# A change to a kernel

A Trainium2 kernel in raw Bass. Each change is traced through the code before it is run; then its result is given, and at the end why.

## The inputs

The reference program's inputs, by name, type and shape:

~~~text
L0_attn_x: float32 [2, 1024, 128]
L0_attn_Wq: float32 [128, 128]
L0_attn_bq: float32 [128]
L0_attn_Wk: float32 [128, 128]
L0_attn_bk: float32 [128]
L0_attn_Wv: float32 [128, 128]
L0_attn_bv: float32 [128]
L0_ffn_router_w: float32 [8, 128]
L0_ffn_w1: float32 [8, 128, 512]
L0_ffn_b1: float32 [8, 512]
L0_ffn_w2: float32 [8, 512, 128]
L0_ffn_b2: float32 [8, 128]
L0_c: float32 [2, 128]
L0_wmod: float32 [128, 768]
L1_attn_Wq: float32 [128, 1024]
L1_attn_Wk: float32 [128, 1024]
L1_attn_Wv: float32 [128, 1024]
L1_attn_Wo: float32 [1024, 128]
L1_attn_rel_emb: float32 [32, 16]
L1_ffn_wi: float32 [512, 128]
L1_ffn_bi: float32 [512]
L1_ffn_wo: float32 [128, 512]
L1_ffn_bo: float32 [128]
L1_ffn_lora_A: float32 [8, 16, 128]
L1_ffn_lora_B: float32 [8, 512, 16]
L1_ffn_gate_w: float32 [8, 128]
L1_ffn_gate_b: float32 [8]
L1_c: float32 [2, 128]
L1_wmod: float32 [128, 768]
~~~

## The kernel

This version passes the check below. Parts that the changes do not touch are left out, as marked.

~~~python
from contextlib import ExitStack
import numpy as np
import concourse.bass as bass
from concourse import mybir
F32 = mybir.dt.float32
F32R = mybir.dt.float32r
BF16 = mybir.dt.bfloat16
U32 = mybir.dt.uint32
ALU = mybir.AluOpType
ACT = mybir.ActivationFunctionType
AX = mybir.AxisListType
P = 128
B, S, D = 2, 1024, 128
TB = S // P
NT = B * TB
E = 8
F = 512
FC = F // P
N = B * S
CAP = -(-3 * N // (2 * E))
CT = CAP // P
H, DK = 16, 64
PAIRS = H // 2
R = 16
BUCKETS = 32
EPS = 1e-5
QK_SCALE = float(D) ** -0.5
NEG = -3.0e38
VEC = 2048
STRIP = S + (TB - 1) * P
CK = 512
STEPS = 4 * TB
UNIT = 2 * TB
ROWS = 64
def rel_one_hot():
    hot = np.zeros((BUCKETS, VEC), np.float32)
    for col in range(VEC - 1):
        rel = col - (S - 1)
        n = abs(rel)
        if n < 8:
            bucket = n
        else:
            bucket = min(8 + (n * n // 64).bit_length() - 1, 15)
        hot[bucket + (16 if rel > 0 else 0), col] = 1.0
    return hot
def build(nc, rel_hot, L0_attn_x, L0_attn_Wq, L0_attn_bq, L0_attn_Wk, L0_attn_bk, L0_attn_Wv, L0_attn_bv,
# ... lines 47 to 50 left out
    with ExitStack() as ctx:
        ctx.enter_context(nc.allow_non_contiguous_dma(reason="small weight rearrangements"))
        def sb(name, shape, dt=F32):
            return ctx.enter_context(nc.sbuf_tensor(name, shape, dt))
        def ps(name, cols):
            return ctx.enter_context(nc.psum_tensor(name, [P, cols], F32))
        def sem(name):
            return ctx.enter_context(nc.semaphore(name))
        slots_in = nc.dram_tensor("slots_in", (E * CAP + N, D), F32, kind="Internal").ap()
        slots_out = nc.dram_tensor("slots_out", (E * CAP, D), F32, kind="Internal").ap()
        bias_vec = nc.dram_tensor("bias_vec", (H, VEC), F32, kind="Internal")
        x = sb("x", [P, NT, D])
        hT = sb("hT", [P, N])
        ident = sb("ident", [P, P])
        mod = sb("mod", [P, 2, B, 4, D])
        modc = sb("modc", [P, 2, 4, B])
        bst = sb("bst", [P, NT, 6])
        mv = sb("mv", [P, NT, 2])
# ... lines 69 to 71 left out
        QS = sb("QS", [P, 2, 2, S], F32R)
        KS = sb("KS", [P, 2, 2, 2, S], F32R)
        stage = sb("stage", [P, 4, CK], F32R)
        V1 = sb("V1", [P, 2, TB, P])
        wpair = sb("wpair", [P, 3, P])
# ... lines 77 to 83 left out
        st = sb("st", [P, 8, NT])
        iota8 = st[:, 1, 0:E]
        ctxT = arena[:, :].rearrange("p (a n) -> p a n", a=PAIRS)
        def part(region, at, n):
            return region[:, at:at + n]
# ... lines 89 to 94 left out
        before = part(arena, 15876, 64).bitcast(BF16)
# ... lines 96 to 98 left out
        slot_g = part(arena, 16088, NT).bitcast(U32)
# ... lines 100 to 117 left out
        tmp1, tmp2 = tmp[:, 0:NT, :], tmp[:, NT:2 * NT, :]
# ... lines 119 to 130 left out
        SC = [ps("SC0", 2 * 512), ps("SC1", 2 * 512)]
        PT = [ps("PTA", 512), ps("PTB", 512)]
        CX = ps("CX", 512)
        MI = ps("MI", 512)
        CX0 = [CX[:, 0:P], MI[:, 0:P]]
        four = [PT[0][:, :], PT[1][:, :], CX[:, :], MI[:, :]]
        four_sc = [SC[0][:, 0:512], SC[0][:, 512:1024], SC[1][:, 0:512], SC[1][:, 512:1024]]
        sems = {}
        def ev(name):
            if name not in sems:
                sems[name] = ctx.enter_context(nc.semaphore("s_" + name))
            return sems[name]
        C_B1, C_BQ, C_BK, C_BI, C_C, C_RW, C_GW, NROWS = 0, 32, 33, 34, 38, 42, 50, 58
        WI, LA, WO, LB = 0, 4, 5, 9
        def bc_rows(ap, n):
            return ap.unsqueeze(2).to_broadcast([ap.shape[0], ap.shape[1], n])
        def bc_tiles(ap, n):
            return ap.unsqueeze(1).to_broadcast([ap.shape[0], n, ap.shape[1]])
        def tiles(b):
            return slice(b * TB, (b + 1) * TB)
        fills0 = [(kind, b, half) for b in range(B) for kind in "qkv" for half in range(2)]
        def out_of(f):
            mine = [g for g in range(f + 1) if (fills0[g][0] == "v") == (fills0[f][0] == "v")]
            return ("v0_out" if fills0[f][0] == "v" else "qk0_out"), len(mine)
        def load_strips(sp, copy, p):
            sp.dma_start(strips[:, copy, :, :],
                         bass.AP(bias_vec, p * (2 * VEC), [[1, P], [VEC, 2], [1, STRIP]])).then_inc(ev("strips%d" % copy), 16)
        def load_weights(sp, p):
            for n, w in enumerate((L1_attn_Wq, L1_attn_Wk, L1_attn_Wv)):
                sp.dma_start(wpair[:, n, :], w[:, bass.ts(p, P)]).then_inc(ev("ld_pair"), 16)
        def stack_half(sp, u, half):
            b, n = (u % 2, u) if isinstance(u, int) else (u[1], 2 * u[0] + u[1])
            for k in range(2):
                sp.wait_ge(ev("low_out"), 4 * n + 2 * half + k + 1)
                at = slice(half * 512, half * 512 + 512)
                for hd in range(2):
                    mine = slice(hd * DK, hd * DK + DK)
                    for part_ in range(2):
                        src = stage[mine, 2 * k + part_, :].bitcast(F32)
                        if k == 0:
                            sp.dma_start(QS[part_ * DK:part_ * DK + DK, b, hd, at].bitcast(F32), src).then_inc(ev("stacked_q"), 16)
                        else:
                            for copy in range(2):
                                sp.dma_start(KS[copy * DK:copy * DK + DK, b, hd, part_, at].bitcast(F32), src).then_inc(ev("stacked_k"), 16)
        def pair_dma(sp, p, last=False):
            sp.wait_ge(ev("scores"), STEPS * p)
            for half in range(2):
                stack_half(sp, (p, 1), half)
            if last:
                return
            sp.wait_ge(ev("proj_full"), 12 * p + 12)
            load_weights(sp, p + 1)
            sp.wait_ge(ev("nmax_done"), STEPS * p + UNIT)
            load_strips(sp, 0, p + 1)
            for half in range(2):
                stack_half(sp, (p + 1, 0), half)
            sp.wait_ge(ev("nmax_done"), STEPS * p + STEPS)
            load_strips(sp, 1, p + 1)
        chunks = [("q", 0), ("k", 0), ("q", 1), ("k", 1), ("v", 0), ("v", 1)]
        def has_chunk(i, last):
            return i < STEPS and i % 2 == 0 and i % UNIT < 12 and not (last and i >= UNIT)
        def act_chunk(act, u, c):
            b, n = (u % 2, u) if isinstance(u, int) else (u[1], 2 * u[0] + u[1])
            kind, q = chunks[c]
            act.wait_ge(ev("proj_full"), 6 * n + c + 1)
            if kind == "v":
                act.copy(V1[:, b, 4 * q:4 * q + 4, :].rearrange("p t d -> p (t d)"), MI[:, :]).then_inc(ev("high_out"), 1)
                return
            k = 0 if kind == "q" else 2
            if not (isinstance(u, int) and u == 0 and q == 0):
                act.wait_ge(ev("stacked_" + kind), (64 if kind == "q" else 128) * (2 * n + q))
            act.mul(stage[:, k, :], MI[:, :], -1.0 if kind == "q" else 1.0).then_inc(ev("high_out"), 1)
        def act_step(act, p, i, first=False, last=False):
            n = STEPS * p + i
            G = STEPS // 2
            if i % 2 == 0 and not (first and i < 4) and i < STEPS + 4:
                g = i // 2 - 2
                act.wait_ge(ev("r_full"), G * p + g + 1)
                if not (first and g < 2):
                    act.wait_ge(ev("ctx_out"), G * p + g - 1)
                act.copy(Rsb[:, g % 2, :], MI[:, 0:P]).then_inc(ev("r_out"), 1)
            if not (first and i < 2) and i < STEPS + 2:
                j = (i - 2) % STEPS
                act.wait_ge(ev("ptA_full"), n - 1)
                if not (first and i < 6):
                    act.wait_ge(ev("pv_done"), G * p + (i - 2) // 2 - 1)
                act.copy(probsT[:, (j // 2) % 2, j % 2, 0:4, :].rearrange("p k q -> p (k q)"),
                         PT[0][:, :]).then_inc(ev("ptA_out"), 1)
            if i < STEPS:
                act.wait_ge(ev("nmax_done"), n + 1)
                if not (first and i < 2):
                    act.wait_ge(ev("ptB_full"), n - 1)
                act.activation(probs[:, i % 2, :], SC[i % 2][:, :], ACT.Exp, bias=nmax[:, i % 4:i % 4 + 1],
                               scale=-1.0, accum_out=rsum[:, i % 4:i % 4 + 1]).then_inc(ev("exp_done"), 1)
            if has_chunk(i, last):
                act_chunk(act, (p + i // UNIT, (i // UNIT + 1) % 2), i % UNIT // 2)
        def pair_act(act, p, first=False, last=False):
            for i in range(STEPS):
                act_step(act, p, i, first, last)
        def dve_chunk(dve, u, c):
            n = u if isinstance(u, int) else 2 * u[0] + u[1]
            kind, q = chunks[c]
            if kind == "v":
                return
            k = 0 if kind == "q" else 2
            dve.wait_ge(ev("high_out"), 6 * n + c + 1)
            dve.scalar_tensor_tensor(out=stage[:, k + 1, :], in0=MI[:, :], scalar=-1.0 if kind == "q" else 1.0,
                                     in1=stage[:, k, :].bitcast(F32), op0=ALU.mult, op1=ALU.subtract).then_inc(ev("low_out"), 1)
        def dve_step(dve, p, i, first=False, last=False):
            n = STEPS * p + i
            if i % 2 == 0 and not (first and i < 6):
                g = i // 2 - 3
                dve.wait_ge(ev("r_out"), STEPS // 2 * p + g + 1)
                dve.wait_ge(ev("pv_done"), STEPS // 2 * p + g + 1)
                gg = g % (STEPS // 2)
                pair = p if g >= 0 else p - 1
                dve.tensor_tensor(arena[:, bass.ds(pair * N + gg * P, P)],
                                  bass.AP(CX, P - 1, [[512, P], [-1, P]]),
                                  bass.AP(Rsb, (g % 2) * P + P - 1, [[2 * P, P], [-1, P]]), ALU.mult).then_inc(ev("ctx_out"), 1)
            if i < STEPS:
                b, qt, hd = i // UNIT, (i % UNIT) // 2, i % 2
                dve.wait_ge(ev("scores"), n + 1)
                if i % UNIT == 0:
                    dve.wait_ge(ev("strips%d" % b), 16 * (p + 1) if isinstance(p, int) else p * 16 + 16)
                at = (TB - 1 - qt) * P
                dve.sem_inc(ev("minimum_started"), 1)
                dve.tensor_tensor_reduce(SC[hd][:, :], SC[hd][:, :], strips[:, b, hd, at:at + S], 1.0, 3.4e38,
                                         ALU.add, ALU.min, nmax[:, i % 4:i % 4 + 1]).then_inc(ev("nmax_done"), 1)
            if not (first and i < 2) and i < STEPS + 2:
                j = (i - 2) % STEPS
                dve.wait_ge(ev("ptB_full"), n - 1)
                if not (first and i < 6):
                    dve.wait_ge(ev("pv_done"), STEPS // 2 * p + (i - 2) // 2 - 1)
                dve.tensor_copy(probsT[:, (j // 2) % 2, j % 2, 4:8, :].rearrange("p k q -> p (k q)"),
                                PT[1][:, :]).then_inc(ev("ptB_out"), 1)
            if has_chunk(i, last):
                dve_chunk(dve, (p + i // UNIT, (i // UNIT + 1) % 2), i % UNIT // 2)
            if i % 2 == 0 and not (first and i < 2) and i < STEPS + 2:
                j = (i - 2) % 4
                dve.wait_ge(ev("exp_done"), n)
                if not (first and i < 6):
                    dve.wait_ge(ev("r_full"), STEPS // 2 * p + i // 2 - 2)
                dve.reciprocal(rinv[:, j:j + 2], rsum[:, j:j + 2]).then_inc(ev("rinv_small"), 1)
                dve.wait_ge(ev("rinv_small"), STEPS // 2 * p + i // 2)
                dve.tensor_copy(rwide[:, j // 2, :, :], rinv[:, j:j + 2].unsqueeze(2).to_broadcast([P, 2, DK])).then_inc(ev("rinv_done"), 1)
        def pair_dve(dve, p, first=False, last=False):
            for i in range(STEPS):
                dve_step(dve, p, i, first, last)
        def pe_chunk(pe, u, c):
            b, n = (u % 2, u) if isinstance(u, int) else (u[1], 2 * u[0] + u[1])
            kind, q = chunks[c]
            if c == 0 and b == 0:
                pe.wait_ge(ev("ld_pair"), (u[0] if not isinstance(u, int) else 0) * 48 + 48)
            if c >= 1 and chunks[c - 1][0] != "v":
                pe.wait_ge(ev("low_out"), 4 * n + c)
            elif not (isinstance(u, int) and u == 0 and c == 0):
                pe.wait_ge(ev("high_out"), 6 * n + c)
            at = b * S + q * CK
            if kind == "v":
                for t in range(4):
                    ins = pe.matmul(MI[:, t * P:(t + 1) * P], hT[:, at + t * P:at + (t + 1) * P], wpair[:, 2, :],
                                    start=True, stop=True)
            else:
                rhs = hT[:, at:at + CK]
                if kind == "q":
                    rhs = bass.AP(hT, at + P - 1, [[N, P], [P, CK // P], [-1, P]])
                ins = pe.matmul(MI[:, :], wpair[:, "qk".index(kind), :], rhs, start=True, stop=True)
            ins.then_inc(ev("proj_full"), 1)
        def pe_step(pe, p, i, first=False, last=False):
            n = STEPS * p + i
            G = STEPS // 2
            if i < STEPS:
                b, qt, hd = i // UNIT, (i % UNIT) // 2, i % 2
                if i % UNIT == 0:
                    pe.wait_ge(ev("stacked_q"), p * 256 + 128 * (b + 1))
                    pe.wait_ge(ev("stacked_k"), p * 512 + 256 * (b + 1))
                if not (first and i < 2):
                    pe.wait_ge(ev("exp_done"), n - 1)
                lhs = QS[:, b, hd, qt * P:(qt + 1) * P]
                for k in range(2):
                    for part_ in range(2):
                        ins = pe.matmul(SC[hd][:, k * 512:(k + 1) * 512], lhs, KS[:, b, hd, part_, k * 512:(k + 1) * 512],
                                        start=(part_ == 0), stop=(part_ == 1))
                ins.then_inc(ev("scores"), 1)
            if not (first and i < 2) and i < STEPS + 2:
                j = (i - 2) % STEPS
                pe.wait_ge(ev("exp_done"), n - 1)
                for half in range(2):
                    if not (first and i < 3):
                        pe.wait_ge(ev("ptA_out" if half == 0 else "ptB_out"), n - 2)
                    for t in range(4):
                        ins = pe.transpose(PT[half][:, t * P:(t + 1) * P],
                                           probs[:, j % 2, (4 * half + t) * P:(4 * half + t + 1) * P], ident[:, :])
                    ins.then_inc(ev("ptA_full" if half == 0 else "ptB_full"), 1)
            if has_chunk(i, last):
                if not (first and i < 4):
                    pe.wait_ge(ev("r_out"), G * p + i // 2 - 1)
                pe_chunk(pe, (p + i // UNIT, (i // UNIT + 1) % 2), i % UNIT // 2)
            if not (first and i < 4):
                g, half = i // 2 - 2, i % 2
                gg = g % G
                vb = gg // TB
                pe.wait_ge(ev("ptA_out" if half == 0 else "ptB_out"), STEPS * p + 2 * g + 2)
                if half == 0 and not (first and g < 1):
                    pe.wait_ge(ev("ctx_out"), G * p + g)
                for t in range(4 * half, 4 * half + 4):
                    for hd in range(2):
                        ins = pe.matmul(CX[hd * DK:(hd + 1) * DK, 0:P],
                                        V1[:, vb, t, hd * DK:(hd + 1) * DK], probsT[:, gg % 2, hd, t, :],
                                        start=(t == 0), stop=(t == TB - 1))
                if half == 1:
                    ins.then_inc(ev("pv_done"), 1)
            if i % 2 == 1 and not (first and i < 3) and i < STEPS + 3:
                g = (i - 3) // 2
                pe.wait_ge(ev("rinv_done"), G * p + g + 1)
                if has_chunk((i - 1) % STEPS if i < STEPS else STEPS, last):
                    c, n6 = (i % UNIT) // 2, 2 * p + i // UNIT + 1
                    if c < 4:
                        pe.wait_ge(ev("low_out"), 4 * n6 + c + 1)
                    else:
                        pe.wait_ge(ev("high_out"), 6 * n6 + c + 1)
                if not (first and g < 1):
                    pe.wait_ge(ev("r_out"), G * p + g)
                pe.transpose(MI[:, 0:P], rwide[:, g % 2, :, :].rearrange("p h d -> p (h d)"),
                             ident[:, :]).then_inc(ev("r_full"), 1)
        def pair_pe(pe, p, first=False, last=False):
            for i in range(STEPS):
                pe_step(pe, p, i, first, last)
        block = ctx.enter_context(nc.Block())
        @block.sync
        def _(sp):
            sp.dma_start(rows[C_B1:C_B1 + 32, :], L0_ffn_b1.rearrange("e (c f) -> (e c) f", c=FC)).then_inc(ev("ld_rows"), 16)
            sp.dma_start(rows[C_BQ:C_BQ + 1, :], L0_attn_bq.unsqueeze(0)).then_inc(ev("ld_rows"), 16)
            sp.dma_start(rows[C_BK:C_BK + 1, :], L0_attn_bk.unsqueeze(0)).then_inc(ev("ld_rows"), 16)
            sp.dma_start(rows[C_BI:C_BI + FC, :], L1_ffn_bi.rearrange("(c f) -> c f", c=FC)).then_inc(ev("ld_rows"), 16)
            sp.dma_start(rows[C_C:C_C + 2, :], L0_c).then_inc(ev("ld_rows"), 16)
            sp.dma_start(rows[C_C + 2:C_C + 4, :], L1_c).then_inc(ev("ld_rows"), 16)
            sp.dma_start(rows[C_RW:C_RW + E, :], L0_ffn_router_w).then_inc(ev("ld_rows"), 16)
            sp.dma_start(rows[C_GW:C_GW + E, :], L1_ffn_gate_w).then_inc(ev("ld_rows"), 16)
            for b in range(B):
                sp.dma_start(x[:, tiles(b), :], L0_attn_x[b].rearrange("(t p) d -> p t d", p=P)).then_inc(ev("ld_x%d" % b), 16)
            sp.dma_start(wmod[0], L0_wmod).then_inc(ev("ld_wmod"), 16)
            for n, w in enumerate((L0_attn_Wq, L0_attn_Wk, L0_attn_Wv)):
                sp.dma_start(w0raw[:, n, :], w).then_inc(ev("ld_w0"), 16)
            sp.dma_start(bvb, L0_attn_bv.unsqueeze(0).to_broadcast([P, D])).then_inc(ev("ld_bv"), 16)
            sp.dma_start(hot_sb, rel_hot).then_inc(ev("ld_rel"), 16)
            sp.dma_start(rel_sb, L1_attn_rel_emb).then_inc(ev("ld_rel"), 16)
            sp.dma_start(wmod[1], L1_wmod).then_inc(ev("ld_wmod1"), 16)
            sp.dma_start(w1, L0_ffn_w1.rearrange("e d f -> d e f")).then_inc(ev("ld_w1"), 16)
            sp.dma_start(w2, L0_ffn_w2.rearrange("e (c f) d -> f e c d", c=FC)).then_inc(ev("ld_w2"), 16)
            sp.dma_start(b2b, L0_ffn_b2.unsqueeze(0).to_broadcast([P, E, D])).then_inc(ev("ld_b2"), 16)
            sp.wait_ge(ev("zeros"), 1)
            sp.dma_start(slots_in[0:E * CAP, :].rearrange("(p r) d -> p (r d)", p=P), zero_rows).then_inc(ev("slots_zeroed"), 16)
            sp.wait_ge(ev("vec_ready"), 4)
            sp.dma_start(bias_vec.ap(), vec_sb).then_inc(ev("vec_stored"), 16)
            sp.wait_ge(ev("vec_stored"), 16)
            load_weights(sp, 0)
            sp.wait_ge(ev("pv0"), NT)
            sp.wait_ge(ev("scores0"), NT)
            load_strips(sp, 0, 0)
            load_strips(sp, 1, 0)
            sp.wait_ge(ev("scattered"), 16 * NT)
            sp.dma_start(slot_rows, slots_in[0:E * CAP, :].rearrange("(t p) d -> p t d", p=P)).then_inc(ev("slots_loaded"), 16)
            for e in range(E):
                sp.wait_ge(ev("expert_out"), e + 1)
                sp.dma_start(slots_out[e * CAP:(e + 1) * CAP, :].rearrange("(t p) d -> p t d", p=P),
                             slot_rows[:, e * CT:(e + 1) * CT, :]).then_inc(ev("slots_stored"), 16)
            for half in range(2):
                stack_half(sp, 0, half)
            pair_dma(sp, 0)
            with sp.Fori(1, PAIRS - 1) as p:
                pair_dma(sp, p)
            pair_dma(sp, PAIRS - 1, last=True)
            sp.wait_ge(ev("nmax_done"), STEPS * PAIRS)
            sp.dma_start(woall, L1_attn_Wo.rearrange("(a p) d -> p a d", p=P)).then_inc(ev("ld_wo"), 16)
            sp.dma_start(raw[:, WI:WI + FC, :], L1_ffn_wi.rearrange("(c p) d -> p c d", p=P)).then_inc(ev("ld_ffn"), 16)
            sp.dma_start(raw[:, LA, :], L1_ffn_lora_A.rearrange("e r d -> (e r) d")).then_inc(ev("ld_ffn"), 16)
            sp.dma_start(raw[:, WO:WO + FC, :], L1_ffn_wo.rearrange("d (c f) -> d c f", c=FC)).then_inc(ev("ld_ffn"), 16)
            for c in range(FC):
                sp.dma_start(raw[:, LB + c, :].rearrange("f (e r) -> f e r", e=E),
                             L1_ffn_lora_B[:, c * P:(c + 1) * P, :].rearrange("e f r -> f e r")).then_inc(ev("ld_ffn"), 16)
            sp.dma_start(bob, L1_ffn_bo.unsqueeze(0).to_broadcast([P, D])).then_inc(ev("ld_ffn"), 16)
            sp.dma_start(gbb, L1_ffn_gate_b.unsqueeze(0).to_broadcast([P, E])).then_inc(ev("ld_ffn"), 16)
            for k in range(4):
                sp.wait_ge(ev("y_ready"), k + 1)
                sp.dma_start(out[k // 2, (k % 2) * 512:(k % 2) * 512 + 512, :].rearrange("(t p) d -> p t d", p=P),
                             x[:, 4 * k:4 * k + 4, :]).then_inc(ev("stored"), 16)
            sp.wait_ge(ev("stored"), 64)
            sp.wait_ge(ev("slots_stored"), 16 * E)
            sp.wait_ge(ev("slots_zeroed"), 16)
        @block.gpsimd
        def _(pool):
            steps = [0]
            def link(ins):
                steps[0] += 1
                ins.then_inc(ev("pool_step"), 1)
                pool.wait_ge(ev("pool_step"), steps[0])
            link(pool.memset(ident[:, :], 0.0))
            pool.affine_select(out=ident[:, :], in_=ident[:, :], compare_op=ALU.not_equal, fill=1.0, base=0,
                               pattern=[[-1, P]], channel_multiplier=1).then_inc(ev("consts"), 1)
            link(pool.memset(before, 1.0))
            pool.affine_select(out=before, in_=before, compare_op=ALU.is_gt, fill=0.0, base=0,
                               pattern=[[1, P]], channel_multiplier=-1).then_inc(ev("consts"), 1)
            link(pool.memset(causal, 0.0))
            pool.affine_select(out=causal, in_=causal, compare_op=ALU.is_ge, fill=NEG, base=0,
                               pattern=[[-1, P]], channel_multiplier=1).then_inc(ev("consts"), 1)
            pool.memset(hot1b[:, 0, :], 0.0).then_inc(ev("consts"), 1)
            pool.memset(ones, 1.0).then_inc(ev("consts"), 1)
            pool.iota(iota8, [[1, E]], base=-E, channel_multiplier=0,
                      allow_small_or_imprecise_dtypes=True).then_inc(ev("consts"), 1)
            pool.iota(iota_n, [[P, NT]], base=E * CAP, channel_multiplier=1,
                      allow_small_or_imprecise_dtypes=True).then_inc(ev("consts"), 1)
            pool.iota(iota_c, [[CAP, E]], base=0, channel_multiplier=0,
                      allow_small_or_imprecise_dtypes=True).then_inc(ev("consts"), 1)
            pool.memset(zero_rows, 0.0).then_inc(ev("zeros"), 1)
            for b in range(B):
                pool.wait_ge(ev("h_ready"), 4 + 2 * b + 2)
                link(pool.tensor_tensor(tmp2[:, tiles(b), :], h[:, tiles(b), :], bc_tiles(mod[:, 0, b, 2, :], TB), ALU.mult))
                link(pool.tensor_tensor(tmp2[:, tiles(b), :], tmp2[:, tiles(b), :], bc_tiles(mod[:, 0, b, 1, :], TB), ALU.add))
            pool.wait_ge(ev("slots_zeroed"), 16)
            pool.wait_ge(ev("slot_numbers"), 1)
            for t in range(NT):
                pool.indirect_dma_start(slots_in, bass.IndirectOffsetOnAxis(ap=slot_s[:, t:t + 1], axis=0),
                                        tmp2[:, t, :], None).then_inc(ev("scattered"), 16)
            pool.wait_ge(ev("slots_stored"), 16 * E)
            for t in range(NT):
                pool.indirect_dma_start(tmp1[:, t, :], None, slots_out,
                                        bass.IndirectOffsetOnAxis(ap=slot_g[:, t:t + 1], axis=0)).then_inc(ev("gathered%d" % (t // TB)), 16)
        @block.scalar
        def _(act):
            act.wait_ge(ev("rows_turned"), 1)
            act.copy(cols[:, 0:NROWS], MI[:, 0:NROWS]).then_inc(ev("cols_ready"), 1)
            act.wait_ge(ev("cols_ready"), 1)
            act.activation(siluT, cols[:, C_C:C_C + 4], ACT.Exp, scale=-1.0).then_inc(ev("silu_exp"), 1)
            act.wait_ge(ev("w0_turned"), 1)
            act.copy(w0T.rearrange("p w d -> p (w d)"), SC[0][:, 0:384]).then_inc(ev("w0T_ready"), 1)
            for k in range(4):
                act.wait_ge(ev("mod_full"), k + 1)
                act.copy(mod[:, k // 2, k % 2, :, :].rearrange("p m d -> p (m d)"), four_sc[k]).then_inc(ev("mod_copied"), 1)
            def norm_roots(n, batches=(0, 1)):
                for b in batches:
                    act.wait_ge(ev("var_ready"), 2 * n + b + 1)
                    act.activation(st[:, 3, tiles(b)], st[:, 2, tiles(b)], ACT.Sqrt).then_inc(ev("root_ready"), 1)
            def norm_out(n, batches=(0, 1)):
                layer, m = n // 2, 2 * (n % 2)
                if n == 0:
                    act.wait_ge(ev("modc_ready"), 2)
                for k in [2 * b + half for b in batches for half in range(2)]:
                    act.wait_ge(ev("h_turned"), 4 * n + k + 1)
                    act.activation(hT[:, k * 512:(k + 1) * 512], four_sc[k], ACT.Identity,
                                   scale=modc[:, layer, m + 1, k // 2:k // 2 + 1],
                                   bias=modc[:, layer, m, k // 2:k // 2 + 1]).then_inc(ev("hT_ready"), 1)
            def norm(n):
                norm_roots(n)
                norm_out(n)
# ... lines 486 to 547 left out
            for k in range(4):
                act.wait_ge(ev("low_full"), k + 1)
                if k >= 1:
                    act.wait_ge(ev("masked"), 2 * k)
                act.copy(lowrank, MI[:, :]).then_inc(ev("low_ready"), 1)
                for j in range(2):
                    for c in range(FC):
# ... lines 555 to 561 left out
        def _(dve):
            steps = [0]
            def link(ins):
                steps[0] += 1
                ins.then_inc(ev("dve_step"), 1)
                dve.wait_ge(ev("dve_step"), steps[0])
            tt, ts, red = dve.tensor_tensor, dve.tensor_scalar, dve.tensor_reduce
            dve.wait_ge(ev("silu_exp"), 1)
            link(ts(siluT, siluT, 1.0, None, ALU.add))
            link(dve.reciprocal(siluT, siluT))
            tt(siluT, siluT, cols[:, C_C:C_C + 4], ALU.mult).then_inc(ev("silu_ready"), 1)
            def norm_stats(n, batches=(0, 1)):
                for b in batches:
                    if n == 0:
                        dve.wait_ge(ev("ld_x%d" % b), 16)
                    for t in range(b * TB, b * TB + TB):
                        ins = dve.bn_stats(bst[:, t, :], x[:, t, :])
                    link(ins)
                    for t in range(b * TB, b * TB + TB):
                        ins = dve.bn_aggr(mv[:, t, :], bst[:, t, :])
                    link(ins)
                    ts(st[:, 2, tiles(b)], mv[:, tiles(b), 1], EPS, None, ALU.add).then_inc(ev("var_ready"), 1)
            def norm_rows(n, batches=(0, 1)):
                for b in batches:
                    dve.wait_ge(ev("var_ready"), 2 * n + b + 1)
                    dve.wait_ge(ev("root_ready"), 2 * n + b + 1)
                    root, var = st[:, 3, tiles(b)], st[:, 2, tiles(b)]
                    link(dve.reciprocal(st[:, 4, tiles(b)], root))
                    link(tt(st[:, 4, tiles(b)], st[:, 4, tiles(b)], var, ALU.mult))
                    link(tt(st[:, 4, tiles(b)], st[:, 4, tiles(b)], root, ALU.add))
                    link(ts(st[:, 4, tiles(b)], st[:, 4, tiles(b)], 0.5, None, ALU.mult))
                    link(dve.reciprocal(st[:, 5, tiles(b)], st[:, 4, tiles(b)]))
                    for t in range(b * TB, b * TB + TB):
                        ins = ts(h[:, t, :], x[:, t, :], mv[:, t, 0:1], st[:, 5, t:t + 1], ALU.subtract, ALU.mult)
                        if t % 4 == 3:
                            ins.then_inc(ev("h_ready"), 1)
            def norm(n):
                norm_stats(n)
                norm_rows(n)
# ... lines 601 to 603 left out
            dve.tensor_copy(modc[:, :, 0:4:2, :], view[:, :, 0:4:2, :]).then_inc(ev("modc_ready"), 1)
            ts(modc[:, :, 1:4:2, :], view[:, :, 1:4:2, :], 1.0, None, ALU.add).then_inc(ev("modc_ready"), 1)
            dve.wait_ge(ev("mod_copied"), 4)
            ts(g_pos, gates, 0.0, None, ALU.is_ge)
# ... lines 608 to 664 left out
            def first_max(best, hot):
                link(red(best, rt[:, 0, :, :], AX.X, ALU.max))
                link(tt(rt[:, 1, :, :], rt[:, 0, :, :], bc_rows(best, E), ALU.is_equal))
                link(tt(rt[:, 1, :, :], rt[:, 1, :, :], bc_tiles(iota8, NT), ALU.mult))
                link(red(st[:, 6, :], rt[:, 1, :, :], AX.X, ALU.min))
                link(tt(hot, bc_tiles(iota8, NT), bc_rows(st[:, 6, :], E), ALU.is_equal))
# ... lines 671 to 684 left out
            link(ts(st[:, 4, :], st[:, 4, :], float(CAP - 1), None, ALU.min))
            tt(slot_g, st[:, 4, :], st[:, 5, :], ALU.add).then_inc(ev("slot_numbers"), 1)
            for k in range(1, 6, 2):
                dve.wait_ge(ev("slots_turned"), k + 1)
                dve.tensor_copy(slotT[:, k * 512:(k + 1) * 512], four[k % 4]).then_inc(ev("slotT_dve"), 1)
            dve.wait_ge(ev("ld_b2"), 16)
            for e in range(E):
                dve.wait_ge(ev("expert_full"), e + 1)
                tt(slot_rows[:, e * CT:(e + 1) * CT, :], PT[e % 2][:, 0:CAP].rearrange("p (t d) -> p t d", d=D),
                   bc_tiles(b2b[:, e, :], CT), ALU.add).then_inc(ev("expert_out"), 1)
            for b in range(B):
                dve.wait_ge(ev("gathered%d" % b), 16 * TB)
                for t in range(b * TB, b * TB + TB):
                    ins = dve.scalar_tensor_tensor(out=tmp1[:, t, :], in0=tmp1[:, t, :], scalar=st[:, 7, t:t + 1],
                                                   in1=mod[:, 0, b, 3, :], op0=ALU.mult, op1=ALU.mult)
                link(ins)
                link(tt(x[:, tiles(b), :], x[:, tiles(b), :], tmp1[:, tiles(b), :], ALU.add))
                norm_stats(2, (b,))
                if b == 0:
                    norm_rows(2, (0,))
            for c in range(3):
                dve_chunk(dve, 0, c)
            norm_rows(2, (1,))
            for c in range(3, 6):
# ... lines 709 to 726 left out
            link(tt(rt[:, 3, :, :], rt[:, 3, :, :], rt[:, 2, :, :], ALU.subtract))
            ts(st[:, 4, :], st[:, 5, :], 1.0, None, ALU.mult).then_inc(ev("hot2_ready"), 1)
            dve.wait_ge(ev("hot2_ready"), 1)
            link(tt(st[:, 7, :], st[:, 7, :], st[:, 5, :], ALU.add))
            def write_out(k):
                dve.wait_ge(ev("y_full"), k + 1)
                y = h[:, 4 * k:4 * k + 4, :]
                dve.scalar_tensor_tensor(out=y, in0=bc_tiles(bob, 4), scalar=2.0,
                                         in1=CX[:, :].rearrange("p (t d) -> p t d", d=D), op0=ALU.mult, op1=ALU.add).then_inc(ev("y_out"), 1)
                dve.wait_ge(ev("y_out"), k + 1)
                for t in range(4):
                    ins = dve.scalar_tensor_tensor(out=y[:, t, :], in0=y[:, t, :], scalar=st[:, 7, 4 * k + t:4 * k + t + 1],
                                                   in1=mod[:, 1, k // 2, 3, :], op0=ALU.mult, op1=ALU.mult)
                link(ins)
                tt(x[:, 4 * k:4 * k + 4, :], x[:, 4 * k:4 * k + 4, :], y, ALU.add).then_inc(ev("y_ready"), 1)
            def spread(k):
                for j in range(2):
                    dve.tensor_copy(hot_wide[:, j, :, :].rearrange("p t (e r) -> p t e r", e=E),
                                    rt[:, 2 + j, 4 * k:4 * k + 4, :].unsqueeze(3).to_broadcast([P, 4, E, R])).then_inc(ev("hot_wide"), 1)
            spread(0)
            for k in range(4):
                dve.wait_ge(ev("low_ready"), k + 1)
                for j in range(2):
                    dve.wait_ge(ev("mask_full"), 2 * k + j + 1)
                    if k >= 1:
                        dve.wait_ge(ev("inter_full"), 8 * k)
                    tt(masked[:, j, :], PT[j][:, :], lowrank, ALU.mult).then_inc(ev("masked"), 1)
                if k + 1 < 4:
                    spread(k + 1)
                if k >= 1:
                    write_out(k - 1)
                for c in range(FC):
                    dve.wait_ge(ev("relu_out"), 8 * k + FC + c + 1)
                    tt(act_r[:, 0, c, :], act_r[:, 0, c, :], act_r[:, 1, c, :], ALU.add).then_inc(ev("hidden_sum"), 1)
            write_out(3)
        @block.tensor
        def _(pe):
            mm = pe.matmul
            pe.wait_ge(ev("consts"), 8)
            pe.wait_ge(ev("ld_rows"), 16 * 8)
            pe.transpose(MI[:, 0:NROWS], rows[0:NROWS, :], ident[0:NROWS, 0:NROWS]).then_inc(ev("rows_turned"), 1)
            pe.wait_ge(ev("ld_w0"), 48)
            for n in range(3):
                ins = pe.transpose(SC[0][:, n * P:(n + 1) * P], w0raw[:, n, :], ident[:, :])
            ins.then_inc(ev("w0_turned"), 1)
            pe.wait_ge(ev("w0T_ready"), 1)
            pe.wait_ge(ev("silu_ready"), 1)
            pe.wait_ge(ev("ld_wmod"), 16)
# ... lines 775 to 781 left out
            for k in range(4):
                mm(four_sc[k], siluT[:, k:k + 1].to_broadcast([P, P]), wmod[k // 2][:, 2 * D:6 * D],
                   start=True, stop=True).then_inc(ev("mod_full"), 1)
            def norm(n, batches=(0, 1)):
                for k in [2 * b + half for b in batches for half in range(2)]:
                    pe.wait_ge(ev("h_ready"), 4 * n + k + 1)
                    for t in range(4):
                        ins = pe.transpose(four_sc[k][:, t * P:(t + 1) * P], h[:, 4 * k + t, :], ident[:, :])
                    ins.then_inc(ev("h_turned"), 1)
            pe.wait_ge(ev("mod_copied"), 4)
            norm(0)
            pe.wait_ge(ev("ld_rel"), 32)
            pe.wait_ge(ev("modc_ready"), 2)
            for k in range(4):
                mm(four[k][0:H, :], rel_sb, hot_sb[:, k * 512:(k + 1) * 512], start=True, stop=True).then_inc(ev("vec_full"), 1)
            pe.wait_ge(ev("vec_ready"), 4)
            for f, (kind, b, half) in enumerate(fills0):
# ... lines 799 to 848 left out
                        pe.wait_ge(ev("att0_out"), j - 1)
                    n = j % TB + 1
                    for t in range(n):
                        ins = mm(CX0[j % 2], tmp[:, (j % 4) * TB + t, :],
                                 v0[:, j // TB * TB + t, :], start=(t == 0), stop=(t == n - 1))
                    ins.then_inc(ev("pv0"), 1)
            norm(1)
            def logits(n, col):
                pe.wait_ge(ev("hT_ready"), 4 * (2 * n + 1) + 4)
                for t in range(NT):
                    ins = mm(MI[:, t * E:(t + 1) * E], hT[:, t * P:(t + 1) * P], cols[:, col:col + E], start=True, stop=True)
                ins.then_inc(ev("logits_full"), 1)
            logits(0, C_RW)
            pe.wait_ge(ev("hot_ready"), 1)
            for t in range(NT):
                mm(MI[:, P + t * E:2 * P], ones, hot1b[:, t:t + 1, :].to_broadcast([P, NT - t, E]),
                   start=(t == 0), stop=False, skip_group_check=True)
            ins = mm(MI[:, P:2 * P], before, hot1b[:, 1:, :].rearrange("p t e -> p (t e)"), start=False, stop=True,
                     skip_group_check=True)
            ins.then_inc(ev("ranks_full"), 1)
            pe.wait_ge(ev("slots_loaded"), 16)
            pe.wait_ge(ev("slot_numbers"), 1)
            for k in range(6):
                if k >= 4:
                    pe.wait_ge(ev("slotT_act" if k % 2 == 0 else "slotT_dve"), (k - 4) // 2 + 1)
                for t in range(4):
                    ins = pe.transpose(four[k % 4][:, t * P:(t + 1) * P], slot_rows[:, 4 * k + t, :], ident[:, :])
# ... lines 876 to 880 left out
            for e in range(E + 1):
                if e < E:
                    for c in range(FC):
                        if e >= 1:
                            pe.wait_ge(ev("gelu_out"), (e - 1) * FC + c + 1)
                        mm(four_sc[c][:, 0:CAP], w1[:, e, c * P:(c + 1) * P], slotT[:, e * CAP:(e + 1) * CAP],
                           start=True, stop=True).then_inc(ev("hidden_full"), 1)
                if e >= 1:
                    d = e - 1
# ... lines 890 to 892 left out
                    for t in range(CT):
                        for c in range(FC):
                            ins = mm(PT[d % 2][:, t * P:(t + 1) * P], gelu[:, d % 2, c, t * P:(t + 1) * P], w2[:, d, c, :],
                                     start=(c == 0), stop=(c == FC - 1))
                    ins.then_inc(ev("expert_full"), 1)
            pe.wait_ge(ev("gelu_out"), E * FC)
            norm(2, (0,))
            pe.wait_ge(ev("hT_ready"), 10)
            for c in range(6):
                pe_chunk(pe, 0, c)
            norm(2, (1,))
            pe.wait_ge(ev("hT_ready"), 12)
            pair_pe(pe, 0, first=True)
            with pe.Fori(1, PAIRS - 1) as p:
                pair_pe(pe, p)
            pair_pe(pe, PAIRS - 1, last=True)
            for i in range(STEPS, STEPS + 4):
                pe_step(pe, PAIRS - 1, i)
            pe.wait_ge(ev("ctx_out"), STEPS // 2 * PAIRS)
# ... lines 912 to 916 left out
                        ins = mm(four[k][:, t * P:(t + 1) * P], lhs, woall[:, a, :], start=(a == 0), stop=(a == PAIRS - 1))
                ins.then_inc(ev("wo_full"), 1)
            pe.wait_ge(ev("ld_ffn"), 16 * 9)
            for n in range(13):
                ins = pe.transpose(SC[n // 8][:, (n % 8) * P:(n % 8) * P + P], raw[:, n, :], ident[:, :])
            ins.then_inc(ev("ffn_turned"), 1)
            pe.wait_ge(ev("wT_ready"), 2)
            norm(3)
            logits(1, C_GW)
            pe.wait_ge(ev("logits_shifted"), 2)
            def choices(k):
                if k >= 1:
                    pe.wait_ge(ev("low_ready"), k)
                mm(MI[:, :], wT[:, LA, :], hT[:, k * 512:(k + 1) * 512], start=True, stop=True).then_inc(ev("low_full"), 1)
                for j in range(2):
                    pe.wait_ge(ev("hot_wide"), 2 * k + j + 1)
                    if k >= 1:
                        pe.wait_ge(ev("masked"), 2 * (k - 1) + j + 1)
                    for t in range(4):
                        ins = pe.transpose(PT[j][:, t * P:(t + 1) * P], hot_wide[:, j, t, :], ident[:, :])
                    ins.then_inc(ev("mask_full"), 1)
# ... lines 938 to 960 left out
_INS = ['L0_attn_x', 'L0_attn_Wq', 'L0_attn_bq', 'L0_attn_Wk', 'L0_attn_bk', 'L0_attn_Wv', 'L0_attn_bv',
# ... lines 962 to 965 left out
def kernel(**inputs):
# ... lines 967 to 971 left out
    for name in ["rel_hot"] + _INS:
        a = rel_one_hot() if name == "rel_hot" else np.ascontiguousarray(inputs[name])
        arrays["in_" + name] = a
        args.append(nc.dram_tensor("in_" + name, a.shape, mybir.dt.from_np(a.dtype), kind="ExternalInput").ap())
    args.append(nc.dram_tensor("out_0", (B, S, D), F32, kind="ExternalOutput").ap())
# ... lines 977 to 980 left out
~~~

## The check

Each version is built for the chip and then run in the instruction-level simulator with its race detector on. The run must end, and the outputs must be finite and agree with the reference within bounds. A version can fail by a data race, a semaphore race, a deadlock, NaN or inf, wrong values, a read of memory that it has not written, or a refusal by the build. The simulator fills memory that was never written with NaN and refuses most reads of bytes that still belong to an earlier tile.

## Change 1, to the kernel above

~~~diff
--- before.py
+++ after.py
@@ -165,13 +165,14 @@
                 at = slice(half * 512, half * 512 + 512)
                 for hd in range(2):
                     mine = slice(hd * DK, hd * DK + DK)
-                    for part_ in range(2):
-                        src = stage[mine, 2 * k + part_, :].bitcast(F32)
+                    for side in range(2):
+                        rows_ = slice(side * DK, side * DK + DK)
                         if k == 0:
-                            sp.dma_start(QS[part_ * DK:part_ * DK + DK, b, hd, at].bitcast(F32), src).then_inc(ev("stacked_q"), 16)
+                            sp.dma_start(QS[rows_, b, hd, at].bitcast(F32),
+                                         stage[mine, side, :].bitcast(F32)).then_inc(ev("stacked_q"), 16)
                         else:
-                            for copy in range(2):
-                                sp.dma_start(KS[copy * DK:copy * DK + DK, b, hd, part_, at].bitcast(F32), src).then_inc(ev("stacked_k"), 16)
+                            sp.dma_start(KS[rows_, b, hd, :, at].bitcast(F32),
+                                         stage[mine, 2:4, :].bitcast(F32)).then_inc(ev("stacked_k"), 16)
         def pair_dma(sp, p, last=False):
             sp.wait_ge(ev("scores"), STEPS * p)
             for half in range(2):
@@ -187,6 +188,8 @@
             sp.wait_ge(ev("nmax_done"), STEPS * p + STEPS)
             load_strips(sp, 1, p + 1)
         chunks = [("q", 0), ("k", 0), ("q", 1), ("k", 1), ("v", 0), ("v", 1)]
+        def chunk_bank(u, c):
+            return four[c % 4] if isinstance(u, int) else MI[:, :]
         def has_chunk(i, last):
             return i < STEPS and i % 2 == 0 and i % UNIT < 12 and not (last and i >= UNIT)
         def act_chunk(act, u, c):
@@ -194,12 +197,12 @@
             kind, q = chunks[c]
             act.wait_ge(ev("proj_full"), 6 * n + c + 1)
             if kind == "v":
-                act.copy(V1[:, b, 4 * q:4 * q + 4, :].rearrange("p t d -> p (t d)"), MI[:, :]).then_inc(ev("high_out"), 1)
+                act.copy(V1[:, b, 4 * q:4 * q + 4, :].rearrange("p t d -> p (t d)"), chunk_bank(u, c)).then_inc(ev("high_out"), 1)
                 return
             k = 0 if kind == "q" else 2
             if not (isinstance(u, int) and u == 0 and q == 0):
-                act.wait_ge(ev("stacked_" + kind), (64 if kind == "q" else 128) * (2 * n + q))
-            act.mul(stage[:, k, :], MI[:, :], -1.0 if kind == "q" else 1.0).then_inc(ev("high_out"), 1)
+                act.wait_ge(ev("stacked_" + kind), 64 * (2 * n + q))
+            act.mul(stage[:, k, :], chunk_bank(u, c), -1.0 if kind == "q" else 1.0).then_inc(ev("high_out"), 1)
         def act_step(act, p, i, first=False, last=False):
             n = STEPS * p + i
             G = STEPS // 2
@@ -234,7 +237,7 @@
                 return
             k = 0 if kind == "q" else 2
             dve.wait_ge(ev("high_out"), 6 * n + c + 1)
-            dve.scalar_tensor_tensor(out=stage[:, k + 1, :], in0=MI[:, :], scalar=-1.0 if kind == "q" else 1.0,
+            dve.scalar_tensor_tensor(out=stage[:, k + 1, :], in0=chunk_bank(u, c), scalar=-1.0 if kind == "q" else 1.0,
                                      in1=stage[:, k, :].bitcast(F32), op0=ALU.mult, op1=ALU.subtract).then_inc(ev("low_out"), 1)
         def dve_step(dve, p, i, first=False, last=False):
             n = STEPS * p + i
@@ -281,20 +284,24 @@
             kind, q = chunks[c]
             if c == 0 and b == 0:
                 pe.wait_ge(ev("ld_pair"), (u[0] if not isinstance(u, int) else 0) * 48 + 48)
-            if c >= 1 and chunks[c - 1][0] != "v":
+            bank = chunk_bank(u, c)
+            if isinstance(u, int):
+                if c >= 4:
+                    pe.wait_ge(ev("low_out"), c - 3)
+            elif c >= 1 and chunks[c - 1][0] != "v":
                 pe.wait_ge(ev("low_out"), 4 * n + c)
-            elif not (isinstance(u, int) and u == 0 and c == 0):
+            else:
                 pe.wait_ge(ev("high_out"), 6 * n + c)
             at = b * S + q * CK
             if kind == "v":
                 for t in range(4):
-                    ins = pe.matmul(MI[:, t * P:(t + 1) * P], hT[:, at + t * P:at + (t + 1) * P], wpair[:, 2, :],
+                    ins = pe.matmul(bank[:, t * P:(t + 1) * P], hT[:, at + t * P:at + (t + 1) * P], wpair[:, 2, :],
                                     start=True, stop=True)
             else:
                 rhs = hT[:, at:at + CK]
                 if kind == "q":
                     rhs = bass.AP(hT, at + P - 1, [[N, P], [P, CK // P], [-1, P]])
-                ins = pe.matmul(MI[:, :], wpair[:, "qk".index(kind), :], rhs, start=True, stop=True)
+                ins = pe.matmul(bank, wpair[:, "qk".index(kind), :], rhs, start=True, stop=True)
             ins.then_inc(ev("proj_full"), 1)
         def pe_step(pe, p, i, first=False, last=False):
             n = STEPS * p + i
@@ -303,7 +310,7 @@
                 b, qt, hd = i // UNIT, (i % UNIT) // 2, i % 2
                 if i % UNIT == 0:
                     pe.wait_ge(ev("stacked_q"), p * 256 + 128 * (b + 1))
-                    pe.wait_ge(ev("stacked_k"), p * 512 + 256 * (b + 1))
+                    pe.wait_ge(ev("stacked_k"), p * 256 + 128 * (b + 1))
                 if not (first and i < 2):
                     pe.wait_ge(ev("exp_done"), n - 1)
                 lhs = QS[:, b, hd, qt * P:(qt + 1) * P]
@@ -455,7 +462,7 @@
             pool.wait_ge(ev("slots_stored"), 16 * E)
             for t in range(NT):
                 pool.indirect_dma_start(tmp1[:, t, :], None, slots_out,
-                                        bass.IndirectOffsetOnAxis(ap=slot_g[:, t:t + 1], axis=0)).then_inc(ev("gathered%d" % (t // TB)), 16)
+                                        bass.IndirectOffsetOnAxis(ap=slot_g[:, t:t + 1], axis=0)).then_inc(ev("gathered%d" % (t // 4)), 16)
         @block.scalar
         def _(act):
             act.wait_ge(ev("rows_turned"), 1)
@@ -570,6 +577,11 @@
             link(ts(siluT, siluT, 1.0, None, ALU.add))
             link(dve.reciprocal(siluT, siluT))
             tt(siluT, siluT, cols[:, C_C:C_C + 4], ALU.mult).then_inc(ev("silu_ready"), 1)
+            def norm_variance(n, b):
+                for t in range(b * TB, b * TB + TB):
+                    ins = dve.bn_aggr(mv[:, t, :], bst[:, t, :])
+                link(ins)
+                ts(st[:, 2, tiles(b)], mv[:, tiles(b), 1], EPS, None, ALU.add).then_inc(ev("var_ready"), 1)
             def norm_stats(n, batches=(0, 1)):
                 for b in batches:
                     if n == 0:
@@ -577,10 +589,7 @@
                     for t in range(b * TB, b * TB + TB):
                         ins = dve.bn_stats(bst[:, t, :], x[:, t, :])
                     link(ins)
-                    for t in range(b * TB, b * TB + TB):
-                        ins = dve.bn_aggr(mv[:, t, :], bst[:, t, :])
-                    link(ins)
-                    ts(st[:, 2, tiles(b)], mv[:, tiles(b), 1], EPS, None, ALU.add).then_inc(ev("var_ready"), 1)
+                    norm_variance(n, b)
             def norm_rows(n, batches=(0, 1)):
                 for b in batches:
                     dve.wait_ge(ev("var_ready"), 2 * n + b + 1)
@@ -693,13 +702,18 @@
                 tt(slot_rows[:, e * CT:(e + 1) * CT, :], PT[e % 2][:, 0:CAP].rearrange("p (t d) -> p t d", d=D),
                    bc_tiles(b2b[:, e, :], CT), ALU.add).then_inc(ev("expert_out"), 1)
             for b in range(B):
-                dve.wait_ge(ev("gathered%d" % b), 16 * TB)
-                for t in range(b * TB, b * TB + TB):
-                    ins = dve.scalar_tensor_tensor(out=tmp1[:, t, :], in0=tmp1[:, t, :], scalar=st[:, 7, t:t + 1],
-                                                   in1=mod[:, 0, b, 3, :], op0=ALU.mult, op1=ALU.mult)
+                for q in (2 * b, 2 * b + 1):
+                    quarter = slice(4 * q, 4 * q + 4)
+                    dve.wait_ge(ev("gathered%d" % q), 16 * 4)
+                    for t in range(4 * q, 4 * q + 4):
+                        ins = dve.scalar_tensor_tensor(out=tmp1[:, t, :], in0=tmp1[:, t, :], scalar=st[:, 7, t:t + 1],
+                                                       in1=mod[:, 0, b, 3, :], op0=ALU.mult, op1=ALU.mult)
+                    link(ins)
+                    link(tt(x[:, quarter, :], x[:, quarter, :], tmp1[:, quarter, :], ALU.add))
+                    for t in range(4 * q, 4 * q + 4):
+                        ins = dve.bn_stats(bst[:, t, :], x[:, t, :])
                 link(ins)
-                link(tt(x[:, tiles(b), :], x[:, tiles(b), :], tmp1[:, tiles(b), :], ALU.add))
-                norm_stats(2, (b,))
+                norm_variance(2, b)
                 if b == 0:
                     norm_rows(2, (0,))
             for c in range(3):
@@ -762,9 +776,13 @@
         @block.tensor
         def _(pe):
             mm = pe.matmul
+            def keep_clock(bank, n):
+                for _ in range(n):
+                    mm(bank[:, 0:P], ident[:, :], ident[:, :], start=True, stop=True)
             pe.wait_ge(ev("consts"), 8)
             pe.wait_ge(ev("ld_rows"), 16 * 8)
             pe.transpose(MI[:, 0:NROWS], rows[0:NROWS, :], ident[0:NROWS, 0:NROWS]).then_inc(ev("rows_turned"), 1)
+            keep_clock(four[0], 12)
             pe.wait_ge(ev("ld_w0"), 48)
             for n in range(3):
                 ins = pe.transpose(SC[0][:, n * P:(n + 1) * P], w0raw[:, n, :], ident[:, :])
@@ -788,6 +806,7 @@
                     for t in range(4):
                         ins = pe.transpose(four_sc[k][:, t * P:(t + 1) * P], h[:, 4 * k + t, :], ident[:, :])
                     ins.then_inc(ev("h_turned"), 1)
+            keep_clock(four[0], 12)
             pe.wait_ge(ev("mod_copied"), 4)
             norm(0)
             pe.wait_ge(ev("ld_rel"), 32)
@@ -852,6 +871,7 @@
                         ins = mm(CX0[j % 2], tmp[:, (j % 4) * TB + t, :],
                                  v0[:, j // TB * TB + t, :], start=(t == 0), stop=(t == n - 1))
                     ins.then_inc(ev("pv0"), 1)
+            keep_clock(four_sc[3], 32)
             norm(1)
             def logits(n, col):
                 pe.wait_ge(ev("hT_ready"), 4 * (2 * n + 1) + 4)
@@ -866,6 +886,8 @@
             ins = mm(MI[:, P:2 * P], before, hot1b[:, 1:, :].rearrange("p t e -> p (t e)"), start=False, stop=True,
                      skip_group_check=True)
             ins.then_inc(ev("ranks_full"), 1)
+            pe.wait_ge(ev("scattered"), 16 * (NT - 2))
+            keep_clock(four_sc[3], 16)
             pe.wait_ge(ev("slots_loaded"), 16)
             pe.wait_ge(ev("slot_numbers"), 1)
             for k in range(6):
@@ -896,12 +918,16 @@
                                      start=(c == 0), stop=(c == FC - 1))
                     ins.then_inc(ev("expert_full"), 1)
             pe.wait_ge(ev("gelu_out"), E * FC)
+            pe.wait_ge(ev("gathered1"), 16 * 4)
+            keep_clock(four_sc[3], 24)
             norm(2, (0,))
             pe.wait_ge(ev("hT_ready"), 10)
             for c in range(6):
                 pe_chunk(pe, 0, c)
             norm(2, (1,))
             pe.wait_ge(ev("hT_ready"), 12)
+            pe.wait_ge(ev("low_out"), 4)
+            pe.wait_ge(ev("high_out"), 6)
             pair_pe(pe, 0, first=True)
             with pe.Fori(1, PAIRS - 1) as p:
                 pair_pe(pe, p)
@@ -920,6 +946,7 @@
             for n in range(13):
                 ins = pe.transpose(SC[n // 8][:, (n % 8) * P:(n % 8) * P + P], raw[:, n, :], ident[:, :])
             ins.then_inc(ev("ffn_turned"), 1)
+            keep_clock(four[0], 28)
             pe.wait_ge(ev("wT_ready"), 2)
             norm(3)
             logits(1, C_GW)
~~~

### Trace

1. The diff, in order.
- `stack_half`: the K copy becomes one DMA per (hd, side), covering both parts; `stacked_k` gets fewer increments.
- `chunk_bank`: unit 0 uses `four[c % 4]` (PTA, PTB, CX, MI); loop units keep MI.
- `act_chunk`, `dve_chunk`, `pe_chunk`: read or write that bank; the `stacked_k` and unit-0 waits change.
- `pe_step`: `stacked_k` threshold.
- gpsimd gathers: `gathered0..3`, four DMAs each.
- `norm_variance` is split from `norm_stats`; the gather loop on the vector engine goes by quarters.
- `keep_clock`: throwaway matmuls into PT[0] (12, 12, 28) and SC[1]'s second bank (32, 16, 24), with new waits on `scattered` (224) and `gathered1` (64).
- Before `pair_pe`: waits `low_out` 4 and `high_out` 6.

2. K stacking. Each half issues 2 hd x 2 sides = 4 DMAs, or 64 per half, 128 per unit, 256 per pair. Source `stage[mine, 2:4, :]` and destination `KS[rows_, b, hd, :, at]` are both [64, 2, 512], with partitions in dim 0. Is part 3 written before the read? SP waits `low_out` 4n+2half+2, and that write of `stage[:, 3]` itself waits for the high part. The scores wait `p * 256 + 128 * (b + 1)` gives 128 at p=0, b=0, 256 at b=1, and 384 at p=1, b=0: it matches. The activation engine waits `64 * (2 * n + q)`: 64 at n=0, q=1, and 128 at n=1, q=0. Are more DMAs outstanding then? Half 1 is not issued until `low_out` 3 or 4, which follows this wait, so each wait asks for the whole of what was issued.

3. Unit 0 banks. c=0..3 go to PTA, PTB, CX, MI; c=4 reuses PTA after `low_out` >= 1, c=5 PTB after `low_out` >= 2. The vector engine increments `low_out` after its read, and it read after `high_out`, so both readers are done. Earlier readers of PT, CX and MI: PE now waits `gathered1`, whose DMAs follow `slots_stored` 128, which follows all eight `expert_out`; those follow the slot copies and the router reads. The first loop user of MI, chunk 0 of unit 1, waits `high_out` 6, and `low_out` 4 covers the rest. Does it deadlock? Chunk 2's high copy waits `stacked_q` 64, which SP issues after `low_out` 1 alone. That chain moves. The activation engine's order here is left out.

4. Quarter gather. `t // 4` yields 0..3, each ending at 64, and `dve.wait_ge(ev("gathered%d" % q), 16 * 4)` takes the full count. The chain of multiply, link, add, link, `bn_stats`, link, `norm_variance` keeps each read behind its write; the second quarter's link covers the first's statistics on the in-order engine. `var_ready` still counts one per batch. No fault here.

5. `keep_clock` operands. `ident` is [128, 128] in SBUF, complete after `consts` 8; the output is 128 fp32 columns within one bank. Legal. The first call writes PT[0] before any printed user.
The second call also writes PT[0]. Could `view`, the source of `modc`, sit there? PE waits `modc_ready` only later, before `mm(four[k][0:H, ...)`. The lines that define `view` are left out, so this stays open.

6. The SC[1] calls. After layer 0 attention, the last `pv0` consumes values derived from the last scores, so the scores readers are behind PE. The 16-matmul call follows norm(1), whose bank was read by the writers of `hT_ready` 8, which `logits(0, ...)` waits for. The 24-matmul call follows `gelu_out` 32. The data in SC[1] is safe.

7. The new wait before the 16: `pe.wait_ge(ev("scattered"), 16 * (NT - 2))`, that is 224. Who raises it? The pool loop issues 16 indirect DMAs back to back, each `.then_inc(ev("scattered"), 16)`, with no wait between them, to a total of 256. Is 224 a definite event? All sixteen can be in flight. The Trainium skill's DMA page says a DMA's 16 arises from engines that finish independently, and that two DMAs in flight sharing a semaphore can satisfy a threshold meant for earlier ones. So 224 can be fourteen complete DMAs, or parts of all sixteen. Nothing after DMA 13 holds DMAs 14 and 15 back. The only other wait, SP's, is `16 * NT`, the whole sum. The neighbouring code avoids partial thresholds: `ld_x0`/`ld_x1`, `ld_wmod`/`ld_wmod1`, and `gathered0..3` are separate semaphores. The guarded matmuls read only `ident`, so values are unharmed, but this is a wait that different increments can meet.

8. The 28-matmul call writes PT[0] after `ffn_turned`. Before it, the output projection puts `four[k][:, t * P:(t + 1) * P]`, so k=0 lies in PT[0], and increments `wo_full` for a reader. Which printed wait puts that reader before `keep_clock`? `ld_ffn` depends on `nmax_done` through SP, not on the reader; the 13 transposes write SC only; `wT_ready` comes after the call. Lines 912 to 916 stand before the projection matmul, where a wait on its own result could cover k=0 only if it sat inside the loop; four distinct banks need none. The reader itself is left out, but no printed line orders it. This looks like a second fault, a PSUM race, later in the run.

9. Weighing. Stacking, bank rotation and quarter gather close. Step 7 is a partial threshold on sixteen unordered DMAs, true on every schedule and met in layer 0. Step 8 is a probable data race on PT[0], met only after the whole layer 1 attention. The forecast is a semaphore race on `scattered`, with the PT[0] race next in likelihood.

Verdict before the run: it fails with a semaphore race (chance of passing: 10 in 100).

### Result

The version failed with a semaphore race.

~~~text
SemaphoreRace: PE (I-4372) waits for semaphore $120 s_scattered >= 224, which can be met by Pool (I-352) (incremented it to 16), Pool (I-355) (incremented it to 32), Pool (I-358) (incremented it to 48), Pool (I-361) (incremented it to 64), Pool (I-364) (incremented it to 80), Pool (I-367) (incremented it to 96), Pool (I-370) (incremented it to 112), Pool (I-373) (incremented it to 128), Pool (I-376) (incremented it to 144), Pool (I-379) (incremented it to 160), Pool (I-382) (incremented it to 176), Pool (I-385) (incremented it to 192), Pool (I-388) (incremented it to 208), Pool (I-391) (incremented it to 224) and also by Pool (I-358) (incremented it to 48), Pool (I-361) (incremented it to 64), Pool (I-364) (incremented it to 80), Pool (I-367) (incremented it to 96), Pool (I-370) (incremented it to 112), Pool (I-373) (incremented it to 128), Pool (I-376) (incremented it to 144), Pool (I-3
~~~

## Trying a fix

Step 7 found it: PE (I-4372) waits for `s_scattered` >= 224, the new `16 * (NT - 2)`, while sixteen Pool DMAs in flight add 16 each, 256 in all. The second list in the message, which is cut, already omits I-352 and I-355. Only the whole sum is definite.

~~~diff
--- before.py
+++ after.py
@@ -887,5 +887,5 @@
                      skip_group_check=True)
             ins.then_inc(ev("ranks_full"), 1)
-            pe.wait_ge(ev("scattered"), 16 * (NT - 2))
+            pe.wait_ge(ev("scattered"), 16 * NT)
             keep_clock(four_sc[3], 16)
             pe.wait_ge(ev("slots_loaded"), 16)
~~~

A wait for 256 needs every one of the sixteen scatters, as SP's own wait does, so no other set of increments meets it. The scatters do not depend on later PE work, so no deadlock arises. The 16 matmuls stay before `slots_loaded`. The main risk is step 8: the 28 matmuls write PT[0] with no printed wait on the reader of `wo_full`, which this fault may have hidden. Chance of passing: 42 in 100.

The patched version failed with a data race.

~~~text
PsumBankConflict: PSUM bank conflict (core 0): PE WRITE(PTA) and the earlier DVE READ(PTA) both use PSUM bank 4, partitions 0-31, and nothing orders them: the earlier instruction is DVE instruction #1572 and engine PE is only synchronized with DVE instructions through #1571. Two engines may not access one 2048-byte PSUM bank within the same 32-partition quadrant at the same time, reads included and whether or not their bytes overlap (here partitions 0-127 on DVE and 0-127 on PE): the bank is one single-ported RAM per partition and the hardware does not arbitrate. On trn2 the NEFF runs to completion and NRT reports TRAINIUM_NC_ERROR_TYPE_PSUM_COLLISION (NRT_EXEC_COMPLETED_WITH_ERR, code 1004), a colliding read can return corrupted data and a colliding Activation or DVE write is mostly dropped; measured for every pairing of a PE write, an Activation read or write and a DVE read or write in one block, clean across quadrants and across banks. Order the two with a semaphore wait, or put them on different banks. (neuron-cc's scheduler fences such pairs, in a pass concourse does not run; Ti
~~~

### A second try, on top of the first

The semaphore race is gone; the fault of step 8, which it hid, now shows. PE writes PTA while DVE instruction #1572 reads it, and PE is synchronized only through #1571. `four[0]` is PTA. The output projection fills it and raises `wo_full`; the reader is left out. PE's last printed wait on DVE before the projection is `ctx_out` at 128, likely #1571, so #1572 is likely that reader for k=0. `ld_ffn` follows SP's `nmax_done` wait, not this read, so `keep_clock(four[0], 28)` is unordered. The other printed calls follow waits that cover their bank's earlier readers or come too early. A repair that leaves these matmuls in PTA must wait for a DVE event after that read. Likely x takes the projection before norm 3's statistics, whose first `var_ready` is 2 * 3 + 0 + 1 = 7. The projection fills all four spare banks, so another of these would not serve.

~~~diff
--- before.py
+++ after.py
@@ -947,4 +947,5 @@
                 ins = pe.transpose(SC[n // 8][:, (n % 8) * P:(n % 8) * P + P], raw[:, n, :], ident[:, :])
             ins.then_inc(ev("ffn_turned"), 1)
+            pe.wait_ge(ev("var_ready"), 7)
             keep_clock(four[0], 28)
             pe.wait_ge(ev("wT_ready"), 2)
~~~

`var_ready` 7 comes from DVE after it has read k=0's projection, so PTA is free. It adds no cycle: `wo_full` and `ffn_turned` are raised before the wait, and norm(3) already waits for `h_ready` 13, which `norm_rows` raises only after `var_ready` 7. Only DVE raises the semaphore, two per norm, so the count is definite. What remains is the left-out order between the reader and the statistics, or a third hidden fault. Chance of passing: 86 in 100.

The patched version passed the check.

The pass confirms both waits in the simulator; the version was not run on a chip. The patch cures both faults. It gives up overlap: the 28 matmuls now start after batch 0's statistics, the 16 after all scatters. That DVE reads the projection before `var_ready` 7 was a guess at left-out lines that the pass supports.

## Why change 1 failed

A wait for at least a count on a semaphore that several unordered DMAs raise races with an increment that it does not count, unless that increment is ordered after the wait or after the increments that it counts. The last two scatters are ordered after neither. The Trainium skill's DMA page gives the reason, since DMAs on one semaphore finish independently on up to 16 engines and can fill a threshold together. Before the change PE had no printed wait on `scattered`; it took `slots_loaded`, which SP starts only after its own wait for the whole sum.

For this first fault only the checker objects. The matmuls after the wait read `ident` and write a scratch bank whose earlier users do not depend on `scattered`. An early pass on a chip would only start throwaway matmuls sooner (not run).

The second fault has its own rule: two engines must not access one PSUM bank in the same quadrant at once, as the message and the Trainium skill's PSUM page say, so even a throwaway result needs the bank's last reader to be done. Before the change, PE's next printed write to PT[0] after the projection was in `choices`, behind norm(3), whose `h_ready` waits follow `var_ready` 7. That this comes after the read rests on left-out lines, and the last run supports it.

The trace in hindsight. Steps 7 and 8 decided it, and both hold. Step 7 named the first race. Step 8 rested on a left-out reader; the second run bears it out, since the conflict on PTA appeared once the first race was gone. The last run passed with the 28 matmuls still in PT[0], behind the added wait.

Step 5 left the second 12-matmul call open because `view` is not printed. That call stays in the patched version, which passed, and this settles it for the simulator only.

To carry over. When a change adds a wait on a semaphore that several unordered DMAs raise, check that every increment outside the threshold is ordered after the wait or after the increments that the threshold counts. Otherwise different sets can meet it, even if the guarded work needs no data from them. When it adds throwaway writes to a PSUM bank, find the wait that puts the last access to that bank by another engine, read or write, before them.
